# Shorter tail of the expert stage: early `lmix` loads, last scatter split by half, final bf16 casts shared between ScalarE and VectorE

A Trainium2 kernel in raw Bass, reviewed for correctness before it was run.

## The reference

~~~python
import numpy as np
import jax
import jax.numpy as jnp
def _softmax(x, axis=-1):
    return jax.nn.softmax(x, axis=axis)
def _gelu(x):
    return jax.nn.gelu(x, approximate=True)
def _silu(x):
    return jax.nn.silu(x)
def _sigmoid(x):
    return jax.nn.sigmoid(x)
def _layernorm(x, axis=-1, eps=1e-05):
    m = jnp.mean(x, axis=axis, keepdims=True)
    v = jnp.var(x, axis=axis, keepdims=True)
    return (x - m) / jnp.sqrt(v + eps)
def _scatter_add(tgt, idx, src, axis=0):
    return tgt.at[idx].add(src)
def _segment_sum(src, seg, n):
    return jax.ops.segment_sum(src, seg, n)
kernel_name = 'mk_prb_d1_jaxref_r4_37ef63'
def setup_inputs(seed: int=0):
    np.random.seed(seed)
    _w = jnp.asarray
    def _L0_attn_setup():
        import jax, jax.numpy as jnp
        import numpy as np
        B, S, E, H = (4, 1024, 256, 16)
        D = E // H
        def _xavier(key, out_f, in_f):
            lim = float(np.sqrt(6.0 / (in_f + out_f)))
            return jax.random.uniform(key, (out_f, in_f), jnp.float32, -lim, lim)
        def _feature_map(t):
            return jax.nn.elu(t) + 1.0
        key = jax.random.key(seed)
        ks = jax.random.split(key, 9)
        x = jax.random.normal(ks[0], (B, S, E), jnp.float32)
        Wq = _xavier(ks[1], E, E)
        Wk = _xavier(ks[2], E, E)
        Wv = _xavier(ks[3], E, E)
        Wo = _xavier(ks[4], E, E)
        bq = jnp.zeros((E,), jnp.float32)
        bk = jnp.zeros((E,), jnp.float32)
        bv = jnp.zeros((E,), jnp.float32)
        bo = jnp.zeros((E,), jnp.float32)
        return {'x': x, 'Wq': Wq, 'bq': bq, 'Wk': Wk, 'bk': bk, 'Wv': Wv, 'bv': bv, 'Wo': Wo, 'bo': bo}
    _L0_attn_in = _L0_attn_setup()
    def _L0_ffn_setup():
        import jax, jax.numpy as jnp
        import numpy as np
        N, T, D = (4, 1024, 256)
        NUM_EXPERTS = 8
        EXPERT_CAP = 2.0
        MLP_RATIO = 4
        HIDDEN = MLP_RATIO * D
        key = jax.random.key(seed)
        k1, k2, k3, k4 = jax.random.split(key, 4)
        x = jax.random.normal(k1, (N, T, D), dtype=jnp.float32)
        gate_w = jax.random.truncated_normal(k2, -2.0, 2.0, (D, NUM_EXPERTS), dtype=jnp.float32) * 0.02
        w1 = jax.random.normal(k3, (NUM_EXPERTS, D, HIDDEN), dtype=jnp.float32) * 0.02
        w2 = jax.random.normal(k4, (NUM_EXPERTS, HIDDEN, D), dtype=jnp.float32) * 0.02
        return {'x': x, 'gate_w': gate_w, 'w1': w1, 'w2': w2}
    _L0_ffn_in = _L0_ffn_setup()
    _d = {'L0_attn_x': _L0_attn_in['x'], 'L0_attn_Wq': _L0_attn_in['Wq'], 'L0_attn_bq': _L0_attn_in['bq'], 'L0_attn_Wk': _L0_attn_in['Wk'], 'L0_attn_bk': _L0_attn_in['bk'], 'L0_attn_Wv': _L0_attn_in['Wv'], 'L0_attn_bv': _L0_attn_in['bv'], 'L0_attn_Wo': _L0_attn_in['Wo'], 'L0_attn_bo': _L0_attn_in['bo'], 'L0_ffn_gate_w': _L0_ffn_in['gate_w'], 'L0_ffn_w1': _L0_ffn_in['w1'], 'L0_ffn_w2': _L0_ffn_in['w2']}
    _x0 = _d['L0_attn_x']
    _d['L0_attn_x'] = jax.random.normal(jax.random.fold_in(jax.random.key(seed), 1), (16, 1024, 256), dtype=_x0.dtype)
    del _x0
    return _d
def reference(L0_attn_x, L0_attn_Wq, L0_attn_bq, L0_attn_Wk, L0_attn_bk, L0_attn_Wv, L0_attn_bv, L0_attn_Wo, L0_attn_bo, L0_ffn_gate_w, L0_ffn_w1, L0_ffn_w2):
    def _L0_attn_ref(x, Wq, bq, Wk, bk, Wv, bv, Wo, bo):
        import jax, jax.numpy as jnp
        import numpy as np
        B, S, E, H = (4, 1024, 256, 16)
        D = E // H
        def _xavier(key, out_f, in_f):
            lim = float(np.sqrt(6.0 / (in_f + out_f)))
            return jax.random.uniform(key, (out_f, in_f), jnp.float32, -lim, lim)
        def _feature_map(t):
            return jax.nn.elu(t) + 1.0
        b, s, _ = x.shape
        Q = (x @ Wq.T + bq).reshape(b, s, H, D)
        K = (x @ Wk.T + bk).reshape(b, s, H, D)
        V = (x @ Wv.T + bv).reshape(b, s, H, D)
        Q = _feature_map(Q)
        K = _feature_map(K)
        KV = jnp.einsum('bshd,bshe->bhde', K, V)
        K_sum = K.sum(axis=1)
        Z = 1.0 / (jnp.einsum('bshd,bhd->bsh', Q, K_sum) + 1e-06)
        out = jnp.einsum('bshd,bhde,bsh->bshe', Q, KV, Z)
        out = out.reshape(b, s, E)
        out = out @ Wo.T + bo
        return out
    def _L0_ffn_ref(x, gate_w, w1, w2):
        import jax, jax.numpy as jnp
        import numpy as np
        N, T, D = (4, 1024, 256)
        NUM_EXPERTS = 8
        EXPERT_CAP = 2.0
        MLP_RATIO = 4
        HIDDEN = MLP_RATIO * D
        x = x.astype(jnp.float32)
        n, t, d = x.shape
        k = int(EXPERT_CAP * t / NUM_EXPERTS)
        scores = jnp.einsum('ntd,de->nte', x, gate_w)
        probs = jax.nn.softmax(scores, axis=-1)
        probs = jnp.transpose(probs, (0, 2, 1))
        g, m = jax.lax.top_k(probs, k)
        xin = jax.vmap(lambda xb, mb: xb[mb])(x, m)
        h = jax.nn.gelu(jnp.einsum('nekd,edf->nekf', xin, w1))
        h = jnp.einsum('nekf,efd->nekd', h, w2)
        weighted = g[..., None] * h
        flat_idx = (m + jnp.arange(n, dtype=m.dtype)[:, None, None] * t).reshape(-1)
        out = jnp.zeros((n * t, d), dtype=jnp.float32).at[flat_idx].add(weighted.reshape(-1, d))
        out = out.reshape(n, t, d)
        return out.astype(jnp.bfloat16)
    x = L0_attn_x
    xn = _layernorm(x, axis=-1)
    x = x + _L0_attn_ref(xn, L0_attn_Wq, L0_attn_bq, L0_attn_Wk, L0_attn_bk, L0_attn_Wv, L0_attn_bv, L0_attn_Wo, L0_attn_bo) + _L0_ffn_ref(xn, L0_ffn_gate_w, L0_ffn_w1, L0_ffn_w2)
    return x
_drawn_inputs = setup_inputs
def setup_inputs(seed=0):
    import zlib
    import numpy as np
    out = dict(_drawn_inputs(seed))
    spreads = {'L0_attn_bq': (0.0, 0.8),
     'L0_attn_bk': (0.0, 0.8),
     'L0_attn_bv': (0.0, 0.1),
     'L0_attn_bo': (0.0, 0.1)}
    factors = {'L0_attn_Wq': 7.54, 'L0_attn_Wk': 4.179}
    for name, (base, spread) in spreads.items():
        noise = np.random.default_rng([zlib.crc32(name.encode()), seed]).standard_normal(out[name].shape)
        drawn = base * np.exp(spread * noise) if base else spread * noise
        out[name] = jnp.asarray(drawn.astype(out[name].dtype))
    for name, factor in factors.items():
        out[name] = (out[name] * factor).astype(out[name].dtype)
    return out
~~~

## The kernel before

This version passed the check below.

Parts that the change does not touch are left out, as marked.

~~~python
from contextlib import ExitStack
import concourse.bass as bass
from concourse import mybir
ALU = mybir.AluOpType
ACT = mybir.ActivationFunctionType
F32 = mybir.dt.float32
F16 = mybir.dt.float16
BF16 = mybir.dt.bfloat16
U32 = mybir.dt.uint32
I32 = mybir.dt.int32
AX = mybir.AxisListType
ds = bass.ds
P = 128
S = 1024
D = 256
E = 8
HID = 1024
CAP = 2 * S // E
HD = 16
NT = S // P
DC = D // P
HC = HID // P
HALF = NT // 2
XSCALE = 2.0 ** 11
EXP_MASK = 0x7F800000
TOP = 8
class Counts:
    def __init__(self):
        self.of = {}
    def add(self, sem, per, step, credit):
        self.of[sem.name] = (per, step, credit)
        return sem
# ... lines 33 to 35 left out
    def credit(self, sem):
        per, step, credit = self.of[sem.name]
        return credit * step
def held(eng, value):
    return value if isinstance(value, int) else eng.to_reg(value)
def block_program(nc, x, Wq, bq, Wk, bk, Wv, bv, Wo, bo, gate_w, w1, w2, out, table, mix, acc):
    NB = x.shape[0]
    NE = NB * E
    LAG = 2
    XR = 3
    QR = LAG + 1
    GB = 4
    NG = NB // GB
    NBODY = 4 * NG
    PIECE_NB = NB // 2
    PIECES = 32 // PIECE_NB
    ROUNDS = CAP // TOP
    TURNS = 3
    HEADS = D // HD
    QUAD = 32
# ... lines 56 to 61 left out
    INST = [(0, GB), (GB, 2 * GB), (2 * GB, NB)]
    PREP = INST[0][1]
# ... lines 64 to 70 left out
    with ExitStack() as whole:
        def sem(name):
            return whole.enter_context(nc.semaphore(name))
        counts = Counts()
        at, credit = counts.at, counts.credit
        def event(name, per=1, step=1, credit=0):
            return counts.add(sem(name), per, step, credit)
        def sb_in(ctx):
            return lambda name, shape, dt: ctx.enter_context(nc.sbuf_tensor(name, shape, dt))
        def ps_in(ctx):
            return lambda name, shape, dt=F32: ctx.enter_context(nc.psum_tensor(name, shape, dt))
# ... lines 82 to 194 left out
        def keep_places(dve, k):
            lanes = slice(0, 2 * rows_of(k))
            dve.wait_ge(taken, at(taken, k, ROUNDS - 1))
            nc.vector.tensor_scalar(topf[lanes, :], topu[lanes, :], rowoff[lanes, k:k + 1], None, ALU.add).then_inc(kept, 1)
        def turn_picks(pe, k, bank):
            lanes = 2 * rows_of(k)
# ... lines 201 to 219 left out
        def merge_halves(dve, k, bank):
# ... lines 221 to 234 left out
            v.tensor_tensor(wins, ranked[:, 0, :, 0:n], second[:, 0, :, :], ALU.max).then_inc(merge_step, 1)
            v.tensor_tensor(far, far, second[:, 1, :, :], ALU.add).then_inc(merge_step, 1)
            dve.wait_ge(merge_step, at(merge_step, k, 3))
            for dst, src in ((gains, wins), (picks, far)):
# ... lines 239 to 243 left out
        with ExitStack() as ctx:
# ... lines 245 to 387 left out
            def _(sp):
# ... lines 389 to 528 left out
                for h in range(2):
                    value = held(sp, at(row_out[h], NB - 1))
                    sp.wait_ge(consts, 1)
                    sp.wait_ge(row_out[h], value)
                    value = held(sp, at(mix_out[h], NB - 1))
                    sp.wait_ge(consts, 1)
                    sp.wait_ge(mix_out[h], value)
            @block.gpsimd
            def _(pool):
                g = nc.gpsimd
                for ev in (*row_out, *mix_out, *piece_done, xm_done, veps_done, rstd_done, *x_turned, kv_done, k_done, kv_used,
                           kv_out, gsub_done, q_proj, qraw_done, q_done, shifted, den, kv_turned, qz_done, mix_done,
                           gel_done, hlo_done, y_mm, y_done, wlo_done, *fin_out):
                    pool.sem_inc(ev, credit(ev))
                g.memset(bias_raw[:, :], 0.0).then_inc(consts, 1)
# ... lines 544 to 568 left out
                def norm(n):
                    value = held(pool, at(aggr_done, n))
                    pool.wait_ge(consts, 1)
                    pool.wait_ge(aggr_done, value)
                    g.tensor_scalar(veps[:, :], moments[:, :, 1], 1e-5, None, ALU.add).then_inc(veps_done, 1)
                    pool.wait_ge(veps_done, at(veps_done, n))
                    pool.wait_ge(rstd_done, at(rstd_done, n, -1))
# ... lines 576 to 589 left out
                def blocks_of(m):
# ... lines 591 to 593 left out
                    g.tensor_copy(kvs[:, :, :], kvring[:, ds(m % QR, 1), :, :].rearrange("p o c t -> p (o c) t")).then_inc(kvs_done, 1)
                    value = held(pool, at(kvs_done, m))
                    pool.wait_ge(consts, 1)
                    pool.wait_ge(kvs_done, value)
# ... lines 598 to 602 left out
                def add_bo(m, u):
                    pool.wait_ge(x2_in, at(x2_in, m))
                    tiles = x2ring[:, ds(m % 2, 1), 2 * u:2 * u + 2, :].rearrange("p o j d -> p (o j) d")
                    g.tensor_tensor(tiles, tiles, bo_all[:, :].unsqueeze(1).to_broadcast([P, 2, D]), ALU.add).then_inc(bo_done, 1)
                for n in range(NB):
                    for j in range(HALF, NT):
# ... lines 609 to 634 left out
            def _(act):
                a = nc.scalar
                act.wait_ge(wprep, at(wprep, 0, 8))
                for i, (src, dst) in enumerate(((pP[0], wq[:, 0, :, :]), (pP[1], wkv[:, 0, :, 0:D]), (pQ, wkv[:, 0, :, D:2 * D]))):
                    act.wait_ge(wturn, at(wturn, 0, i))
                    a.activation(dst, src[:, :].rearrange("p (c e) -> p c e", c=DC), ACT.Copy,
                                        scale=wsc[:, (0, 2, 2)[i]:(0, 2, 2)[i] + 1]).then_inc(whi, 1)
                a.activation(wg[:, 0, :, :], graw[:, :, :], ACT.Copy, scale=wsc[:, 1:2]).then_inc(whi, 1)
                act.wait_ge(wturn, at(wturn, 0, 3))
                a.activation(woT[:, :, :], pD[:, :].rearrange("p (c e) -> p c e", c=DC), ACT.Copy).then_inc(whi, 1)
                def high(n, j):
                    h, jj = divmod(j, HALF)
                    act.wait_ge(xm_done, at(xm_done, n, j))
                    if jj == 0:
                        act.wait_ge(row_out[h], at(row_out[h], n, -1))
                        for i in range(HALF):
                            act.wait_ge(x_turned[j + i], at(x_turned[j + i], n, -1))
                    a.activation(xhl[h][:, jj, 0, :, :].rearrange("p c t -> p (c t)"), xm[:, j % HALF, :], ACT.Copy,
                                            scale=rstd[:, j:j + 1]).then_inc(hi_done, 1)
                def keys(n, j):
# ... lines 655 to 658 left out
                    a.activation(kv1[:, j % 4, :, 0:P], pP[j % 2][:, :].rearrange("p (c t) -> p c t", c=2 * DC),
                                 ACT.Copy, scale=winv[:, 2:3]).then_inc(kv_done, 1)
                    act.wait_ge(kneg_done, at(kneg_done, n, j))
                    a.activation(ek[:, j % 2, :], ek[:, j % 2, :], ACT.Exp, scale=-1.0).then_inc(ek_done, 1)
# ... lines 663 to 673 left out
                def sums_out(n):
                    act.wait_ge(kv_used, at(kv_used, n, NT - 1))
                    a.activation(kvring[:, n % QR, :, :].rearrange("p c t -> p (c t)"), pKV[:, 0:DC * (P + 1)], ACT.Copy).then_inc(kv_out, 1)
                def shift(m):
                    act.wait_ge(den, at(den, m))
                    a.activation(dd[:, :], pE[:, 0:P], ACT.Identity, bias=eps[:, 0:1]).then_inc(shifted, 1)
                def blocks_out(m, alone=False):
                    act.wait_ge(kv_turned, at(kv_turned, m))
                    a.activation(kvT[:, :, :].rearrange("p c t -> p (c t)"), banks_kv[not alone][:, 0:DC * P], ACT.Copy).then_inc(kvT_done, 1)
                def folded_out(m, alone=False):
                    act.wait_ge(mo_mm, at(mo_mm, m))
                    a.activation(mo[:, :, :].rearrange("p c d -> p (c d)"), banks_mo[not alone][:, :], ACT.Copy).then_inc(mo_done, 1)
                act.wait_ge(consts, at(consts, 0, 9))
                act.wait_ge(rstd_done, at(rstd_done, 0))
# ... lines 688 to 730 left out
            def _(dve):
# ... lines 732 to 740 left out
                def moments_of(n):
                    value = held(dve, at(veps_done, n, -1))
                    dve.wait_ge(consts, 1)
                    dve.wait_ge(veps_done, value)
                    if not (isinstance(n, int) and n == 0):
                        value = held(dve, at(xm_done, n, -1))
                        dve.wait_ge(consts, 1)
                        dve.wait_ge(xm_done, value)
                    value = held(dve, at(stat_done, n))
                    dve.wait_ge(consts, 1)
                    dve.wait_ge(stat_done, value)
# ... lines 752 to 756 left out
                v.tensor_scalar(bqT_neg[:, :], bqT[:, :], -1.0, None, ALU.mult)
                v.tensor_scalar(bqT_one[:, :], bqT[:, :], 1.0, None, ALU.add)
                v.memset(eps[:, :], 1e-6)
                for col, src in ((0, wraw[:, 0, :, :]), (2, wraw[:, 1, :, :]), (3, wraw[:, 2, :, :])):
                    v.tensor_reduce(wmax[:, col:col + 1], src, AX.XY, ALU.max, apply_absolute_value=True)
                v.tensor_reduce(wmax[:, 1:2], graw[:, :, :], AX.XY, ALU.max, apply_absolute_value=True).then_inc(wprep, 1)
                v.tensor_reduce(wmax[:, 4:5], bias_raw[:, :], AX.X, ALU.max, apply_absolute_value=True).then_inc(wprep, 1)
                v.tensor_tensor(row01[:, :], ident[:, 0:1], ident[:, 1:2], ALU.add).then_inc(wprep, 1)
                v.memset(bias_lhs[:, :], XSCALE).then_inc(wprep, 1)
                dve.wait_ge(wfold, at(wfold, 0))
# ... lines 767 to 780 left out
                for i, (src, s, hi, lo) in enumerate((
# ... lines 782 to 784 left out
                        (None, 1, wg[:, 0, :, :], wg[:, 1, :, :]))):
                    full = graw[:, :, :] if src is None else src[:, :].rearrange("p (c e) -> p c e", c=DC)
                    dve.wait_ge(whi, at(whi, 0, i))
                    v.scalar_tensor_tensor(out=lo, in0=full, scalar=wsc[:, s:s + 1], in1=hi,
# ... lines 789 to 799 left out
                v.scalar_tensor_tensor(out=bias_rows[:, :], in0=bias_hi[:, :], scalar=ident[:, 0:1],
                                                in1=bias_tmp[:, :], op0=ALU.mult, op1=ALU.add).then_inc(wprep, 1)
                v.tensor_scalar(bias_lhs[:, :], bias_lhs[:, :], row01[:, 0:1], None, ALU.mult).then_inc(wprep, 1)
                def root_of(n):
                    if not (isinstance(n, int) and n == 0):
                        dve.wait_ge(lo_done, at(lo_done, n, -1))
                    dve.wait_ge(rpow_done, at(rpow_done, n))
# ... lines 807 to 822 left out
                def gate_probs(n, h):
                    dve.wait_ge(gexp_done, at(gexp_done, n, h))
                    v.tensor_reduce(gsum[:, h, :], gexp[:, h, :, :], AX.X, ALU.add).then_inc(gsum_done, 1)
                    dve.wait_ge(gsum_done, at(gsum_done, n, h))
                    v.reciprocal(grec[:, h, :], gsum[:, h, :]).then_inc(grec_done, 1)
# ... lines 828 to 838 left out
                def k_feature(n, j):
# ... lines 840 to 842 left out
                    v.scalar_tensor_tensor(
                        out=phik[:, j % 4, :].rearrange("p (c t) -> p c t", c=DC), in0=kv1[:, j % 4, 0:DC, 0:P], scalar=0.0,
                        in1=ek[:, j % 2, :].rearrange("p (c t) -> p c t", c=DC), op0=ALU.max, op1=ALU.add).then_inc(k_done, 1)
                def invert(m):
                    dve.wait_ge(shifted, at(shifted, m))
# ... lines 848 to 857 left out
                def divide(m, u, alone=False):
                    h, c = divmod(u, DC)
                    q = qring[:, ds(m % QR, 1), c, h * HALF * P:(h + 1) * HALF * P].rearrange("p o t -> p (o t)")
                    dve.wait_ge(bcast, at(bcast, m, u))
                    v.tensor_tensor(qz[h][:, c, :], q, banks_z[not alone][u][:, :], ALU.mult).then_inc(qz_done, 1)
                def add_x(m, u, alone=False):
                    dve.wait_ge(bo_done, at(bo_done, m, u))
                    dve.wait_ge(out_mm, at(out_mm, m, u))
                    tiles = x2ring[:, ds(m % 2, 1), 2 * u:2 * u + 2, :].rearrange("p o j d -> p (o j) d")
                    v.tensor_tensor(tiles, tiles, pair(banks_o[not alone][u]), ALU.add).then_inc(mix_done, 1)
                def piece(n, q):
                    i = q % 2
# ... lines 870 to 876 left out
                def offsets():
# ... lines 878 to 883 left out
                    for k in range(3):
                        v.tensor_scalar(rowpart[:, 0, k:k + 1], rowbit[:, k, 0:1], float(S // E), float(INST[k][0] * S), ALU.mult, ALU.add)
                        last = v.tensor_scalar(rowpart[:, 1, k:k + 1], rowbit[:, k, 1:2], float(S // 2 // rows_of(k)), None, ALU.mult)
                    last.then_inc(off_step, 1)
                    dve.wait_ge(off_step, at(off_step, 1))
                    v.tensor_tensor(rowoff[:, :], rowpart[:, 0, :], rowpart[:, 1, :], ALU.add).then_inc(off_step, 1)
                def fold_scales():
                    for i in range(2):
# ... lines 892 to 917 left out
                def body(n, s2, nxt):
                    m = n - LAG
                    for j in range(NT):
# ... lines 921 to 937 left out
                        if nxt:
                            for i in ((0, 1, 2), (3, 4, 5), (6, 7))[j] if j < 3 else ():
                                stats_of(n + 1, i)
                            if j == 3:
# ... lines 942 to 1006 left out
            def _(pe):
# ... lines 1008 to 1072 left out
                def reciprocals(m, u, alone=False):
                    h, c = divmod(u, DC)
                    bank = banks_z[not alone][u]
                    if u == 0:
                        pe.wait_ge(zsplit, at(zsplit, m, 3))
                    if u == 1 and not alone:
                        pe.wait_ge(mo_done, at(mo_done, m))
                    if u >= 2:
# ... lines 1081 to 1086 left out
                def output(m, u, alone=False):
                    h = u // 2
                    bank = pair(banks_o[not alone][u])
                    if u == 0:
                        pe.wait_ge(mo_done, at(mo_done, m))
                    if u % 2 == 0:
                        pe.wait_ge(qz_done, at(qz_done, m, 2 * h + 1))
                    if u == 1 and not alone:
                        pe.wait_ge(qz_done, at(qz_done, m, 2))
                    pe.wait_ge(mix_done, at(mix_done, m, u - 2))
# ... lines 1097 to 1101 left out
                def turn_kv(m, alone=False):
                    if not alone:
                        pe.wait_ge(mix_done, at(mix_done, m, -1))
                    for c in range(DC):
                        last = t.transpose(banks_kv[not alone][:, c * P:(c + 1) * P], kvm[:, c, :], ident[:, :])
                    last.then_inc(kv_turned, 1)
                def fold_o(m, alone=False):
                    pe.wait_ge(kvT_done, at(kvT_done, m))
                    for c in range(DC):
                        last = t.matmul(banks_mo[not alone][:, c * D:(c + 1) * D], kvT[:, c, :], woT[:, c, :], start=True, stop=True)
                    last.then_inc(mo_mm, 1)
                pe.wait_ge(wprep, at(wprep, 0, 18))
# ... lines 1114 to 1180 left out
                for u in range(4):
                    output(m + 1, u, True)
        with ExitStack() as ctx:
            sb, ps = sb_in(ctx), ps_in(ctx)
            w1s.append(sb("w1s1", [P, 2, DC, HID], F16))
            w2s.append(sb("w2s1", [P, 2, HC, D], F16))
            gel = sb("gel", [P, 2, 512], F32)
            hid = sb("hid", [P, 4, 2, 512], F16)
            yo = [sb(f"yo{i}", [P, 4, D], F32) for i in range(2)]
            fmix = sb("fmix", [P, 2, 2, D], F32)
            facc = sb("facc", [P, 2, 2, D], F32)
            fffn = sb("fffn", [P, 2, 2, D], BF16)
            lmix = sb("lmix", [P, GB * NT, D], F32)
            lacc = sb("lacc", [P, GB * NT, D], F32)
            lffn = sb("lffn", [P, 2, HALF, D], BF16)
            LP = 2 * GB
            pH = [ps(f"pH{i}", [P, 512]) for i in range(4)]
            pY = [ps(f"pY{i}", [P, 2, D]) for i in range(2)]
            pN = ps("pN", [P, 512])
            pR = ps("pR", [P, 512])
            h_mm = event("h_mm", per=HC)
            hhi_done = event("hhi_done", per=HC)
            y_half = event("y_half")
            added = [event(f"added{i}", step=64) for i in range(2)]
            fin_in = [event(f"fin_in{i}", step=32) for i in range(2)]
            fin_cast = event("fin_cast")
            fin_done = event("fin_done")
            lmix_in = event("lmix_in", step=16)
            lacc_in = [event(f"lacc_in{i}", step=16) for i in range(LP)]
            lcast = event("lcast")
            ldone = event("ldone")
            lout = [event(f"lout{i}", step=16) for i in range(LP)]
            LAST = 4 * NBODY - 1
            FIN0 = 16
            G1, G2 = GB, 2 * GB
            bodies = [(0, 1, False, False), (1, G1 - 1, False, False), (G1 - 1, G1, False, False), (G1, G1 + 1, True, False),
                      (G1 + 1, G2 - 1, True, False), (G2 - 1, G2, True, False), (G2, NBODY - 1, True, False),
                      (NBODY - 1, NBODY, True, True)]
            def top_turn(b, q):
                return (1, 4 * b + q) if b < G1 else (2, 4 * (b - G1) + q) if b < G2 else (0, 0)
            last_rows = [dram[(NG - 1) * GB * S:NG * GB * S, :].rearrange("(s p) d -> p s d", p=P)
                         for dram in (mix, acc, out.rearrange("n t d -> (n t) d"))]
            def piece_of(i):
                return slice(i * HALF, (i + 1) * HALF)
            def run_b(eng, body):
                for lo, hi, fin, last in bodies:
                    if hi - lo == 1:
                        body(lo, fin, last)
                    else:
                        with eng.Fori(lo, hi) as b:
                            body(b, fin, last)
            def fin_rows(dram, b, q):
                f = b * 4 + (q - FIN0)
                return dram[ds(f * (2 * P), 2 * P), :].rearrange("(s p) d -> p s d", p=P)
            out_rows = out.rearrange("n t d -> (n t) d")
            def first(b, q):
                return isinstance(b, int) and b == 0 and q < 2
            def parts_of(q, last):
                if last and q >= 2:
# ... lines 1240 to 1243 left out
            def _(sp):
                def turn(b, q):
                    i = q % 2
                    value = held(sp, at(rows_in[i], 2 * b, q // 2))
                    sp.wait_ge(consts, 1)
                    sp.wait_ge(rows_in[i], value)
                    if not (isinstance(b, int) and b == 0 and q < 2):
                        value = held(sp, at(h_mm, 4 * b, HC * (q - 2) + HC - 1))
                        sp.wait_ge(consts, 1)
                        sp.wait_ge(h_mm, value)
                    turn_rows(sp, i)
                def load_part(load, r):
                    value = held(sp, at(wlo_done, load, r - 4))
                    sp.wait_ge(consts, 1)
                    sp.wait_ge(wlo_done, value)
                    sp.dma_start(staged(r), part_src(load % E, r)).then_inc(part_in[r], 16)
                def load_sums(b, q):
                    i = q % 2
                    if q == 0:
                        for par in range(2):
                            value = held(sp, at(added[par], 2 * b, -1))
                            sp.wait_ge(consts, 1)
                            sp.wait_ge(added[par], value)
                    value = held(sp, at(fin_out[i], 2 * b, q // 2 - FIN0 // 2 - 1))
                    sp.wait_ge(consts, 1)
                    sp.wait_ge(fin_out[i], value)
                    sp.dma_start(fmix[:, i, :, :], fin_rows(mix, b, q)).then_inc(fin_in[i], 16)
                    sp.dma_start(facc[:, i, :, :], fin_rows(acc, b, q)).then_inc(fin_in[i], 16)
                def body(b, fin, last):
                    for q in range(4):
                        ahead, parts = parts_of(q, last)
                        if not (last and q == 3):
                            turn(b, q + 1)
                        for r in parts:
                            load_part(2 * b + ahead, r)
                        if fin:
                            load_sums(b, q)
                        if last and q == 0:
                            sp.dma_start(lmix[:, :, :], last_rows[0]).then_inc(lmix_in, 16)
                run_b(sp, body)
                for i in range(LP):
                    if i % (LP // 2) == 0:
                        sp.wait_ge(added[2 * i // LP], at(added[2 * i // LP], LAST // 2))
                    sp.dma_start(lacc[:, piece_of(i), :], last_rows[1][:, piece_of(i), :]).then_inc(lacc_in[i], 16)
                for i in range(2):
                    if NG > 1:
                        sp.wait_ge(fin_out[i], at(fin_out[i], 8 * (NG - 1) - 1))
                for i in range(LP):
                    sp.wait_ge(lout[i], at(lout[i], 0))
            @block.gpsimd
            def _(pool):
                g = nc.gpsimd
                def body(b, fin, last):
                    for q in range(4):
                        i = q % 2
                        if not first(b, q):
                            pool.wait_ge(added[i], at(added[i], 2 * b, q // 2 - 1))
                        if not (last and q >= 2):
                            pool.wait_ge(xT_in[i], at(xT_in[i], 2 * b, q // 2))
                            if q == 2 and isinstance(b, int) and b + 1 in (G1, G2):
                                pool.wait_ge(picks_done, at(picks_done, (b + 1) // GB))
                            gather(pool, b, q + 2)
                        value = held(pool, at(y_done, 4 * b, 2 * q + 1))
                        pool.wait_ge(consts, 1)
                        pool.wait_ge(y_done, value)
                        for s in range(4):
                            g.indirect_dma_start(
                                acc, bass.IndirectOffsetOnAxis(ap=idx[q][:, s:s + 1], axis=0), yo[i][:, s, :], None,
                                compute_op=ALU.add).then_inc(added[i], 16)
                run_b(pool, body)
                for par in range(2):
                    pool.wait_ge(added[par], at(added[par], LAST // 2))
            @block.scalar
            def _(act):
                a = nc.scalar
                def hidden(b, q, hc):
                    c = cur[(q // 2) % 2]
                    k = HC * q + hc
                    act.wait_ge(h_mm, at(h_mm, 4 * b, k))
                    act.wait_ge(hlo_done, at(hlo_done, 4 * b, k - 2))
                    a.activation(gel[:, hc % 2, :], pH[hc % 4][:, :], ACT.Gelu_apprx_tanh, scale=c[:, 0:1]).then_inc(gel_done, 1)
                    act.wait_ge(gel_done, at(gel_done, 4 * b, k))
                    act.wait_ge(y_mm, at(y_mm, 4 * b, k - 4))
                    a.activation(hid[:, hc % 4, 0, :], gel[:, hc % 2, :], ACT.Copy, scale=c[:, 1:2]).then_inc(hhi_done, 1)
                def store(b, q):
                    i = q % 2
                    act.wait_ge(fin_done, at(fin_done, 4 * b, q - FIN0))
                    act.dma_start(fin_rows(out_rows, b, q), fmix[:, i, :, :]).then_inc(fin_out[i], 16)
                def store_last(i):
                    act.wait_ge(ldone, at(ldone, i))
                    act.dma_start(last_rows[2][:, piece_of(i), :], lmix[:, piece_of(i), :]).then_inc(lout[i], 16)
                hidden(0, 0, 0)
                hidden(0, 0, 1)
                def body(b, fin, last):
                    for q in range(4):
                        more = not (last and q == 3)
                        ahead, parts = parts_of(q, last)
                        for hc in range(2, HC):
                            hidden(b, q, hc)
                            if parts and hc in (3, 6):
                                r = parts[hc // 6]
                                if hc == 3 and r == 0:
                                    act.wait_ge(y_mm, at(y_mm, 4 * b, HC * q - 1))
                                weight_high(act, 2 * b + ahead, r, ahead % 2)
                        if more:
                            hidden(b, q + 1, 0)
                            hidden(b, q + 1, 1)
                        if fin:
                            store(b, q)
                run_b(act, body)
                for i in range(LP):
                    store_last(i)
            @block.vector
            def _(dve):
                v = nc.vector
                def hidden_low(b, q, hc):
                    k = HC * q + hc
                    dve.wait_ge(hhi_done, at(hhi_done, 4 * b, k))
                    v.scalar_tensor_tensor(out=hid[:, hc % 4, 1, :], in0=gel[:, hc % 2, :],
                                                       scalar=cur[(q // 2) % 2][:, 1:2], in1=hid[:, hc % 4, 0, :],
                                                       op0=ALU.mult, op1=ALU.subtract).then_inc(hlo_done, 1)
                def weigh(b, q):
                    i = q % 2
                    if not first(b, q):
                        dve.wait_ge(added[i], at(added[i], 2 * b, q // 2 - 1))
                    for s in range(4):
                        if s == 0:
                            dve.wait_ge(y_half, at(y_half, 4 * b, q))
                        if s == 2:
                            dve.wait_ge(y_mm, at(y_mm, 4 * b, HC * q + HC - 1))
                        last = v.tensor_scalar(yo[i][:, s, :], pY[s // 2][:, s % 2, :], gains[:, ds((b * 4 + q) * 4 + s, 1)],
                                               cur[(q // 2) % 2][:, 4:5], ALU.mult, ALU.mult)
                        if s % 2 == 1:
                            last.then_inc(y_done, 1)
                def finish(b, q):
                    i = q % 2
                    dve.wait_ge(fin_in[i], at(fin_in[i], 2 * b, q // 2 - FIN0 // 2))
                    v.tensor_copy(fffn[:, i, :, :], facc[:, i, :, :]).then_inc(fin_cast, 1)
                    dve.wait_ge(fin_cast, at(fin_cast, 4 * b, q - FIN0))
                    v.tensor_tensor(fmix[:, i, :, :], fmix[:, i, :, :], fffn[:, i, :, :], ALU.add).then_inc(fin_done, 1)
                def finish_last(i):
                    if i == 0:
                        dve.wait_ge(lmix_in, at(lmix_in, 0))
                    dve.wait_ge(lacc_in[i], at(lacc_in[i], 0))
                    v.tensor_copy(lffn[:, i % 2, :, :], lacc[:, piece_of(i), :]).then_inc(lcast, 1)
                    dve.wait_ge(lcast, at(lcast, i))
                    v.tensor_tensor(lmix[:, piece_of(i), :], lmix[:, piece_of(i), :], lffn[:, i % 2, :, :], ALU.add).then_inc(ldone, 1)
                hidden_low(0, 0, 0)
                hidden_low(0, 0, 1)
                def top_slot(b, q, part):
                    k, turn = top_turn(b, q)
                    if k > 0:
                        if turn == 0 and part == 4:
                            dve.wait_ge(p_turned, at(p_turned, k))
                            dve.wait_ge(taken, at(taken, k - 1, ROUNDS - 1))
                            v.tensor_copy(rows[0:2 * rows_of(k), :], pN[0:2 * rows_of(k), :]).then_inc(rows_done, 1)
                        if 0 < turn < 12:
                            top_part(dve, k, turn - 1, part)
                        if turn == 12 and part == 0:
                            keep_places(dve, k)
                        if turn == 12 and part == 6:
                            keep_ranked(dve, k, pN)
                        if turn == 13 and part == 4:
                            merge_halves(dve, k, pR)
                def body(b, fin, last):
                    for q in range(4):
                        ahead, parts = parts_of(q, last)
                        if parts and parts[0] == 0:
                            dve.wait_ge(y_done, at(y_done, 4 * b, 2 * q - 1))
                            fetch_scales(dve, 2 * b + ahead, ahead % 2)
                        for hc in range(2, HC):
                            hidden_low(b, q, hc)
                            if parts and hc in (3, 6):
                                weight_low(dve, 2 * b + ahead, parts[hc // 6], ahead % 2)
                            top_slot(b, q, hc - 2)
                        if not (last and q == 3):
                            hidden_low(b, q + 1, 0)
                        top_slot(b, q, 6)
                        if fin:
                            finish(b, q)
                        if q == 0 and b in (G1, G2):
                            dve.wait_ge(picks_done, at(picks_done, b // GB))
                        weigh(b, q)
                        if not (last and q == 3):
                            hidden_low(b, q + 1, 1)
                            top_slot(b, q, 7)
                            top_slot(b, q, 8)
                        else:
                            for i in range(LP // 2 - 1):
                                finish_last(i)
                for b in range(NBODY):
                    body(b, b >= GB, b == NBODY - 1)
                for i in range(LP // 2 - 1, LP):
                    finish_last(i)
            @block.tensor
            def _(pe):
                t = nc.tensor
                terms = [(0, 0), (0, 1), (1, 0)]
                def product1(b, q, hc):
                    i, w = q % 2, w1s[(q // 2) % 2]
                    if hc == 0:
                        pe.wait_ge(xT_in[i], at(xT_in[i], 2 * b, q // 2))
                        if q % 2 == 0:
                            pe.wait_ge(wlo_done, at(wlo_done, 2 * b, 4 * (q // 2) + 1))
                    pe.wait_ge(gel_done, at(gel_done, 4 * b, HC * q + hc - 4))
                    for k, (ad, aw) in enumerate(terms):
                        for c in range(DC):
                            last = t.matmul(pH[hc % 4][:, :], w[:, aw, c, hc * P:(hc + 1) * P], xgT[i][:, ad, c, :],
                                            start=k == 0 and c == 0, stop=k == 2 and c == DC - 1)
                    last.then_inc(h_mm, 1)
                def product2(b, q, hc):
                    w = w2s[(q // 2) % 2]
                    if hc == 0 and q % 2 == 0:
                        pe.wait_ge(wlo_done, at(wlo_done, 2 * b, 4 * (q // 2) + 3))
                    pe.wait_ge(hlo_done, at(hlo_done, 4 * b, HC * q + hc))
                    for s in range(4):
                        if hc == 0 and s % 2 == 0:
                            pe.wait_ge(y_done, at(y_done, 4 * b, 2 * (q - 1) + s // 2))
                        for k, (ad, aw) in enumerate(terms):
                            last = t.matmul(pY[s // 2][:, s % 2, :], hid[:, hc % 4, ad, s * P:(s + 1) * P], w[:, aw, hc, :],
# ... lines 1464 to 1469 left out
                product1(0, 0, 1)
                def body(b, fin, last):
                    for q in range(4):
                        more = not (last and q == 3)
                        for hc in range(2, HC):
                            product1(b, q, hc)
                            product2(b, q, hc - 2)
                            k, turn = top_turn(b, q) if isinstance(b, int) else (0, 0)
                            if k > 0:
                                if turn == 0 and hc == 4:
# ... lines 1480 to 1491 left out
def kernel(L0_attn_x, L0_attn_Wq, L0_attn_bq, L0_attn_Wk, L0_attn_bk, L0_attn_Wv, L0_attn_bv, L0_attn_Wo, L0_attn_bo,
# ... lines 1493 to 1498 left out
    for name, a in [("x", L0_attn_x), ("Wq", L0_attn_Wq), ("bq", L0_attn_bq), ("Wk", L0_attn_Wk), ("bk", L0_attn_bk),
# ... lines 1500 to 1503 left out
        args.append(nc.dram_tensor(f"in_{name}", a.shape, F32, kind="ExternalInput").ap())
    shape = tuple(arrays["in_x"].shape)
    tokens = shape[0] * shape[1]
    out = nc.dram_tensor("out_0", shape, F32, kind="ExternalOutput").ap()
    table = nc.dram_tensor("table", (tokens, 2 * D), F16).ap()
    mix = nc.dram_tensor("mix", (tokens, D), F32).ap()
    acc = nc.dram_tensor("acc", (tokens, D), F32).ap()
# ... lines 1511 to 1514 left out
~~~

## The change

The change shortens the serial tail after the last expert turn. The last group's `mix` rows are loaded piece by piece during body `G1 - 1`, well before they are needed. The last scatter-add is issued in two halves with semaphores of their own, so that each half's `acc` rows can be read back as soon as they land. The closing bf16 casts alternate between VectorE (even pieces) and ScalarE (odd pieces), and the last regular `finish` moves behind the last `weigh`.

~~~diff
--- before.py
+++ after.py
@@ -1204,11 +1204,12 @@
             added = [event(f"added{i}", step=64) for i in range(2)]
             fin_in = [event(f"fin_in{i}", step=32) for i in range(2)]
             fin_cast = event("fin_cast")
             fin_done = event("fin_done")
-            lmix_in = event("lmix_in", step=16)
+            lmix_in = event("lmix_in", per=LP, step=16)
+            added_end = [event(f"added_end{i}", step=32) for i in range(2)]
             lacc_in = [event(f"lacc_in{i}", step=16) for i in range(LP)]
-            lcast = event("lcast")
+            lcast = [event(f"lcast{i}") for i in range(2)]
             ldone = event("ldone")
             lout = [event(f"lout{i}", step=16) for i in range(LP)]
             LAST = 4 * NBODY - 1
             FIN0 = 16
@@ -1277,14 +1278,17 @@
                         for r in parts:
                             load_part(2 * b + ahead, r)
                         if fin:
                             load_sums(b, q)
-                        if last and q == 0:
-                            sp.dma_start(lmix[:, :, :], last_rows[0]).then_inc(lmix_in, 16)
+                        if isinstance(b, int) and b == G1 - 1:
+                            for i in (2 * q, 2 * q + 1):
+                                sp.dma_start(lmix[:, piece_of(i), :], last_rows[0][:, piece_of(i), :]).then_inc(lmix_in, 16)
                 run_b(sp, body)
                 for i in range(LP):
-                    if i % (LP // 2) == 0:
-                        sp.wait_ge(added[2 * i // LP], at(added[2 * i // LP], LAST // 2))
+                    if i == 0:
+                        sp.wait_ge(added[0], at(added[0], LAST // 2))
+                    if i >= LP // 2 and i % 2 == 0:
+                        sp.wait_ge(added_end[i // 2 - 2], at(added_end[i // 2 - 2], 0))
                     sp.dma_start(lacc[:, piece_of(i), :], last_rows[1][:, piece_of(i), :]).then_inc(lacc_in[i], 16)
                 for i in range(2):
                     if NG > 1:
                         sp.wait_ge(fin_out[i], at(fin_out[i], 8 * (NG - 1) - 1))
@@ -1302,18 +1306,22 @@
                             pool.wait_ge(xT_in[i], at(xT_in[i], 2 * b, q // 2))
                             if q == 2 and isinstance(b, int) and b + 1 in (G1, G2):
                                 pool.wait_ge(picks_done, at(picks_done, (b + 1) // GB))
                             gather(pool, b, q + 2)
-                        value = held(pool, at(y_done, 4 * b, 2 * q + 1))
-                        pool.wait_ge(consts, 1)
-                        pool.wait_ge(y_done, value)
+                        if not (last and q == 3):
+                            value = held(pool, at(y_done, 4 * b, 2 * q + 1))
+                            pool.wait_ge(consts, 1)
+                            pool.wait_ge(y_done, value)
                         for s in range(4):
+                            if last and q == 3 and s % 2 == 0:
+                                pool.wait_ge(y_done, at(y_done, 4 * b, 2 * q + s // 2))
                             g.indirect_dma_start(
                                 acc, bass.IndirectOffsetOnAxis(ap=idx[q][:, s:s + 1], axis=0), yo[i][:, s, :], None,
-                                compute_op=ALU.add).then_inc(added[i], 16)
+                                compute_op=ALU.add).then_inc(added_end[s // 2] if last and q == 3 else added[i], 16)
                 run_b(pool, body)
                 for par in range(2):
-                    pool.wait_ge(added[par], at(added[par], LAST // 2))
+                    pool.wait_ge(added[par], at(added[par], LAST // 2 - par))
+                    pool.wait_ge(added_end[par], at(added_end[par], 0))
             @block.scalar
             def _(act):
                 a = nc.scalar
                 def hidden(b, q, hc):
@@ -1328,8 +1336,13 @@
                 def store(b, q):
                     i = q % 2
                     act.wait_ge(fin_done, at(fin_done, 4 * b, q - FIN0))
                     act.dma_start(fin_rows(out_rows, b, q), fmix[:, i, :, :]).then_inc(fin_out[i], 16)
+                def cast_last(i):
+                    act.wait_ge(lacc_in[i], at(lacc_in[i], 0))
+                    if i >= 2:
+                        act.wait_ge(ldone, at(ldone, i - 2))
+                    a.activation(lffn[:, i % 2, :, :], lacc[:, piece_of(i), :], ACT.Copy).then_inc(lcast[1], 1)
                 def store_last(i):
                     act.wait_ge(ldone, at(ldone, i))
                     act.dma_start(last_rows[2][:, piece_of(i), :], lmix[:, piece_of(i), :]).then_inc(lout[i], 16)
                 hidden(0, 0, 0)
@@ -1351,8 +1364,10 @@
                         if fin:
                             store(b, q)
                 run_b(act, body)
                 for i in range(LP):
+                    if i % 2 == 0:
+                        cast_last(i + 1)
                     store_last(i)
             @block.vector
             def _(dve):
                 v = nc.vector
@@ -1382,12 +1397,13 @@
                     dve.wait_ge(fin_cast, at(fin_cast, 4 * b, q - FIN0))
                     v.tensor_tensor(fmix[:, i, :, :], fmix[:, i, :, :], fffn[:, i, :, :], ALU.add).then_inc(fin_done, 1)
                 def finish_last(i):
                     if i == 0:
-                        dve.wait_ge(lmix_in, at(lmix_in, 0))
-                    dve.wait_ge(lacc_in[i], at(lacc_in[i], 0))
-                    v.tensor_copy(lffn[:, i % 2, :, :], lacc[:, piece_of(i), :]).then_inc(lcast, 1)
-                    dve.wait_ge(lcast, at(lcast, i))
+                        dve.wait_ge(lmix_in, at(lmix_in, 0, LP - 1))
+                    if i % 2 == 0:
+                        dve.wait_ge(lacc_in[i], at(lacc_in[i], 0))
+                        v.tensor_copy(lffn[:, 0, :, :], lacc[:, piece_of(i), :]).then_inc(lcast[0], 1)
+                    dve.wait_ge(lcast[i % 2], at(lcast[i % 2], i // 2))
                     v.tensor_tensor(lmix[:, piece_of(i), :], lmix[:, piece_of(i), :], lffn[:, i % 2, :, :], ALU.add).then_inc(ldone, 1)
                 hidden_low(0, 0, 0)
                 hidden_low(0, 0, 1)
                 def top_slot(b, q, part):
@@ -1418,9 +1434,9 @@
                             top_slot(b, q, hc - 2)
                         if not (last and q == 3):
                             hidden_low(b, q + 1, 0)
                         top_slot(b, q, 6)
-                        if fin:
+                        if fin and not (last and q == 3):
                             finish(b, q)
                         if q == 0 and b in (G1, G2):
                             dve.wait_ge(picks_done, at(picks_done, b // GB))
                         weigh(b, q)
@@ -1428,8 +1444,9 @@
                             hidden_low(b, q + 1, 1)
                             top_slot(b, q, 7)
                             top_slot(b, q, 8)
                         else:
+                            finish(b, q)
                             for i in range(LP // 2 - 1):
                                 finish_last(i)
                 for b in range(NBODY):
                     body(b, b >= GB, b == NBODY - 1)
~~~

## The check

The check is the build for the chip, then a run in the instruction-level simulator with its race detector on. The run must end, and the outputs must be finite and agree with the reference within bounds. The ways it can end:

A. it passes
B. a data race: two accesses to the same memory (SBUF, PSUM or DRAM) that nothing orders, a PSUM bank conflict among them
C. a semaphore race: a wait that different increments can meet, or an increment or clear that is not ordered with a wait and can change what the wait sees
D. deadlock or hang: instructions wait on each other for ever, whether the build finds the cycle, the simulator stops, or the run times out
E. NaN or inf turns up in an output or on the way
F. wrong values: finite, but they differ from the reference by more than the check allows
G. a read of memory that was never written or still holds another tile's data, or an access out of bounds
H. the build refuses the kernel: no space, an operand or instruction that the hardware rules do not allow, or a check of the builder such as low-precision accumulation
I. the chip stops the program with an error

## The review, before the run

Sizes: NB=16, NBODY=16, LP=8, G1=4, LAST=63. Each `lacc`/`lmix` piece is 512 rows, so two pieces make one sample.

**`lmix` early load.** `run_b` calls body 3 with an int, so `b == G1 - 1` fires there exactly once. Over q=0..3 it issues pieces 2q and 2q+1, eight DMAs of 16. The only wait is `at(lmix_in, 0, LP - 1)` = 128, the full total. SP waited for all of `mix_out` at the end of the first block, and nothing else in this stage writes `lmix` before the load. By body 3, SP's `h_mm` waits place it after every engine's earlier use of that SBUF. Safe.

**Split scatter, counts.**
- In turn 63 each `added_end[s // 2]` receives 2×16 = 32, and `at(added_end[i], 0)` is 32.
- `added[1]` now ends at 31×64, and Pool's final wait uses index `LAST // 2 - par` = 30, which matches. `added[0]` still reaches 32×64.
- The other waits on `added[1]` (`weigh`, `load_sums`, Pool) reach at most index 30. No stale wait for index 31 is visible.

**Split scatter, order.** Before the last scatter, Pool waits `added[1]` at (30, 0), so turn 61 has landed. SP's wait on `added_end` inherits that. `y_done` counts two per turn. The increment on s=1 covers s=0 because VectorE completes in order, so sending s=0,1 early is sound.

**Which rows each half touches.** Pieces 4,5 wait for `added_end[0]` and pieces 6,7 for `added_end[1]`. This needs columns s=0,1 to be sample 14 and s=2,3 to be sample 15. CAP=256 is two 128-row columns per sample and expert, which fits. The old code already read pieces 0..3 while turn 63 was in flight, so disjoint rows were accepted. The exact column order sits in omitted lines of `merge_halves`.

**Moved `finish`.** `finish(15, 3)` now follows `weigh(15, 3)`. That `weigh` needs PE and `added[1]` index 30, neither of which depends on the `fin_done` increment of `finish(15, 3)`. ACT reaches `store(15, 3)` only after all its `hidden` calls. No cycle.

**Cast hand-off.** `lcast[0]` goes 1..4 for pieces 0,2,4,6 and `lcast[1]` goes 1..4 for 1,3,5,7. The wait `at(lcast[i % 2], i // 2)` matches both. ACT runs cast 1, stores 0,1, cast 3, stores 2,3 and so on. Cast 3 needs `ldone(1)`, which needs cast 1. No deadlock. ACT's overwrite of `lffn[:, 1]` is ordered by `ldone(i - 2)`.

**Least trusted place: `lffn[:, 0]` on VectorE.** Copy 2 overwrites the buffer that add 0 reads. Before, the wait for `lcast` of copy i−1, issued after add i−2, proved that add complete. Now only add 1 and the waits for ACT's `lcast[1]` and for `lacc_in[2]` stand between, and neither cast 1 nor that load depends on add 0. Copies 4 and 6 are alike: casts 3 and 5 imply `ldone(1)` and `ldone(3)`, while adds 2 and 4 are needed.

So only VectorE program order protects this write-after-read. The Trainium skill's VectorE page describes an in-order engine whose unsafe unsynchronised case is a read after a write. Here the earlier instruction only reads this buffer, and a whole add lies between, so the values should be right. A detector that demands a completion between any two conflicting accesses of one engine would report it. The existing `y_done` wait ahead of `fetch_scales` guards a reuse of the same kind, so the doubt is real.

**Numerics and build.** An ACT `Copy` from fp32 to bf16 replaces a VectorE copy, and the reference's bf16 rounding is kept. `Copy` is already used in this kernel. There is no new SBUF or PSUM, only three more semaphores.

Every count closes. The residual risk is the one same-engine reuse, then the column order.

A 0.53, B 0.34, C 0.03, D 0.03, E 0.01, F 0.03, G 0.01, H 0.01, I 0.01

Forecast: A

## The result

The version failed with a data race.

~~~text
RaceCondition: Single-core race (core 0)
WRITE(lffn) without proper synchronization with prior op READ(lffn) which is DVE instruction #2392, but this WRITE is only synchronized with DVE instructions through #2391.
Prior Instruction I-17303 : DVE TensorTensor wait:S[lcast0]>=1 out=[dt.float32@lmix_set:[[8192, 128], [1, 1024]]] in=[dt.float32@lmix_set:[[8192, 128], [1, 1024]], dt.bfloat16@lffn_set:[[2048, 128], [1, 1024]]] op=AluOpType.add  update:S[ldone]++1
Current Instruction I-17307 : DVE TensorCopy wait:S[lacc_in2]>=16 out=[dt.bfloat16@lffn_set:[[2048, 128], [1, 1024]]] in=[dt.float32@lacc_set+2048:[[8192, 128], [1, 1024]]]  update:S[lcast0]++1
~~~

## The repair

A later version passed the same check. Against the failing version:

~~~diff
--- before.py
+++ after.py
@@ -1395,18 +1395,20 @@
                     dve.wait_ge(fin_in[i], at(fin_in[i], 2 * b, q // 2 - FIN0 // 2))
                     v.tensor_copy(fffn[:, i, :, :], facc[:, i, :, :]).then_inc(fin_cast, 1)
                     dve.wait_ge(fin_cast, at(fin_cast, 4 * b, q - FIN0))
                     v.tensor_tensor(fmix[:, i, :, :], fmix[:, i, :, :], fffn[:, i, :, :], ALU.add).then_inc(fin_done, 1)
                 def finish_last(i):
                     if i == 0:
                         dve.wait_ge(lmix_in, at(lmix_in, 0, LP - 1))
                     if i % 2 == 0:
                         dve.wait_ge(lacc_in[i], at(lacc_in[i], 0))
+                        if i > 0:
+                            dve.wait_ge(ldone, at(ldone, i - 2))
                         v.tensor_copy(lffn[:, 0, :, :], lacc[:, piece_of(i), :]).then_inc(lcast[0], 1)
                     dve.wait_ge(lcast[i % 2], at(lcast[i % 2], i // 2))
                     v.tensor_tensor(lmix[:, piece_of(i), :], lmix[:, piece_of(i), :], lffn[:, i % 2, :, :], ALU.add).then_inc(ldone, 1)
                 hidden_low(0, 0, 0)
                 hidden_low(0, 0, 1)
                 def top_slot(b, q, part):
                     k, turn = top_turn(b, q)
                     if k > 0:
                         if turn == 0 and part == 4:
~~~

## Why

The fault is a reuse of `lffn[:, 0]` on VectorE that no semaphore orders. In `finish_last`, the even pieces copy into it with `v.tensor_copy(lffn[:, 0, :, :], lacc[:, piece_of(i), :]).then_inc(lcast[0], 1)`. The `tensor_tensor` that follows reads the buffer and increments `ldone`. Two pieces later the next even copy overwrites the same bytes.

The tool names one such pair, and the operands give the trips. The prior instruction writes `lmix_set` at offset 0 and waits `S[lcast0]>=1`, so it is the add of piece 0. The current one waits `S[lacc_in2]>=16` and reads `lacc_set+2048`. A piece is 4 × 256 = 1024 elements, so that is the copy of piece 2.

VectorE's order up to that copy is:

1. Copy 0 writes `lffn[:, 0]` and increments `lcast[0]`.
2. Add 0 waits `lcast[0]` ≥ 1, reads `lffn[:, 0]` and increments `ldone`.
3. Add 1 waits `lcast[1]` ≥ 1. That comes from ScalarE's `cast_last(1)`, which waits only `lacc_in[1]`, because its `ldone` wait starts at `if i >= 2`.
4. Copy 2 waits `lacc_in[2]` and writes `lffn[:, 0]`.

The newest VectorE completion known at step 4 is copy 0's. That fits "only synchronized with DVE instructions through #2391", with add 0 as #2392. The tool does not print #2391, so calling it copy 0 is a reading of code order.

In the version before, every piece's copy was on VectorE. Copy 1 was issued after add 0, and VectorE waited for copy 1's `lcast` before it reached copy 2. That wait also proved add 0 complete. Moving the odd copies to ScalarE made the wait one on another engine's cast, and the proof went with it.

By the same count copies 4 and 6 are unordered too. Cast 3 waits `at(ldone, 1)`, which proves adds 0 and 1, but copy 4 needs add 2. Cast 5 proves adds up to 3, but copy 6 needs add 4. The tool reported only the first pair, so whether it would report these two was not seen.

The repair adds `if i > 0:` and `dve.wait_ge(ldone, at(ldone, i - 2))` before the even copy. With one increment per add, it waits for `ldone` to reach 1, 3 and 5 at pieces 2, 4 and 6, which are exactly adds 0, 2 and 4. `ldone` is raised by VectorE alone and those adds stand earlier in its program, so the wait cannot block for ever.

It is a cure and not a silencer: the write now waits for completion of the read it must follow. The guard only skips piece 0, which has no earlier reader.

Those two lines are the whole diff, and the repaired version passed. The early `lmix` load, the `added_end` split and the moved `finish` are unchanged in it and do not touch `lffn`, so they needed no repair. ScalarE's casts are unchanged too: moving them took the old proof away, but the casts themselves needed no repair. The evidence does not settle whether the simulator's values would have been wrong without the wait.

## On a chip

Harm on a chip is not shown and looks unlikely. The VectorE page of the Trainium skill measures stale data for a read straight after a write on that engine and says one intervening VectorE op removes it; here the order is write after read, with add 1 in between. The page does not measure this case, so program order alone is not shown to be a guarantee; the check objects because no completion is proved.

## The review in hindsight

The review found the exact place: `lffn[:, 0]`, copy 2 against add 0, and also why the old `lcast` wait used to cover it and the new one does not. It gave B 0.34 and still forecast A.

"So only VectorE program order protects this write-after-read" was right, and nothing printed contradicts "so the values should be right". The step that went wrong is the weighing after them: those sentences bear on whether the data would be correct, while the check also runs a race detector. The review named a detector that would report the reuse, yet its forecast took it as more likely that program order on one engine would be accepted for a write after a read; nothing printed supports that.

The code pointed the other way. The review itself cited the `y_done` wait ahead of `fetch_scales` as guarding the same kind of same-engine reuse. In the version that passed, every reuse of `lffn` was covered by a completion wait, as the review worked out. The changed code also gives ScalarE `act.wait_ge(ldone, at(ldone, i - 2))` before it overwrites `lffn[:, 1]`, and VectorE gets no counterpart for `lffn[:, 0]`. Having shown that a proof of completion was lost, the review should have let that decide. Its other findings agree with the repaired run, which keeps all those lines and passes.

## What to carry to other kernels

When a step moves from one engine to another, list what the old engine's wait on that step also proved. A wait on a later instruction's completion may have been the only thing ordering a buffer's reuse on the same engine, and a wait on the new engine need not replace it. For each buffer that a new copy refills, as `lffn[:, 0]` is here, find the wait or explicit drain that proves each earlier reader complete, even when reader and writer share an engine: the race detector here did not accept program order for it.
